# A change to a kernel

A Trainium2 kernel in raw Bass for eight cores. Each change is traced through the code before it is run; then its result is given, and at the end why.

## The inputs

The reference program's inputs, by name, type and shape, before any split over the cores:

~~~text
x: float32 [1, 16, 2048, 2048]
L0_conv_w: float32 [1, 16, 16]
L0_conv_qw1: float32 [1, 2048, 1, 2, 16]
L0_conv_qw2: float32 [1, 2048, 1, 2, 16]
L0_conv_kw1: float32 [1, 2048, 1, 2, 16]
L0_conv_kw2: float32 [1, 2048, 1, 2, 16]
L0_conv_qdd: float32 [1, 2048, 1, 16]
L0_conv_kdd: float32 [1, 2048, 1, 16]
L1_conv_qw1: float32 [1, 2048, 1, 2, 16]
L1_conv_qw2: float32 [1, 2048, 1, 2, 16]
L1_conv_kw1: float32 [1, 2048, 1, 2, 16]
L1_conv_kw2: float32 [1, 2048, 1, 2, 16]
L1_conv_qdd: float32 [1, 2048, 1, 16]
L1_conv_kdd: float32 [1, 2048, 1, 16]
L1_conv_w: float32 [1, 16, 16]
~~~

## The kernel

This version passes the check below.

~~~python
import itertools
from contextlib import ExitStack
import concourse.bass as bass
from concourse import mybir
ALU = mybir.AluOpType
ACT = mybir.ActivationFunctionType
AX = mybir.AxisListType
F32 = mybir.dt.float32
P = 128
LAYERS = 2
RANK = 2
CORES = 8
TB = 128
SB = 2
MATS = TB
BATCHES = TB // MATS
PIECES = 1
SIDE = 128
PAIRS = SIDE // SB
GROUP = 8
GROUPS = SIDE // GROUP
GROUP_PAIRS = GROUP // SB
STEP = 32
STEP_GROUPS = STEP // GROUP
STEP_PAIRS = STEP // SB
ROUNDS = SIDE // STEP
SLOTS = 3
RINGS = 2
K_SLOTS = 8
FIRSTS = RANK + 1
DEPTHS = {"dve": 3, "pool": 3}
WARMUPS = 20
PARTS = 2
EXTRA = 8
AHEAD = 5
LENT = 57
PHASES = (("k", 0), ("q", 0), ("q", 1), ("k", 1))
def build(nc, x, base, q_factors, k_factors, out):
    STRIPS, HALVES = x.shape[:2]
    M = base.shape[2]
    FACTORS = FIRSTS + RANK * M
    E = P // M
    BLOCKS = STRIPS // PAIRS
    PIECE = SIDE // E
    PIECE_PAIRS = PIECE // SB
    TILES = [(h, bl) for h in range(HALVES) for bl in range(BLOCKS)]
    STEPS = [(tile, p, r) for tile in range(len(TILES)) for p in range(len(PHASES)) for r in range(ROUNDS)]
    K_STEPS = [step for step, (_, p, _) in enumerate(STEPS) if PHASES[p][0] == "k"]
    assert x.shape[2] == 1 and TB == SIDE and STEP == 2 * PIECE
    early, late = range(PIECE), range(PIECE, STEP)
    items = {
        "dve": [("piece", (layer, bl)) for layer, bl in ((0, 0), (1, 0), (0, 1), (1, 1))],
        "pool": [("rows", (h, layer, r, those)) for h in range(HALVES) for layer in range(LAYERS)
                 for r in range(ROUNDS) for those in (early, late)],
    }
    SENT_STEPS = 2
    X_AT = (0, PAIRS + EXTRA)
    Y_AT = (PAIRS, EXTRA)
    AHEAD_CHUNKS = EXTRA // GROUP_PAIRS
    def falling(tile, p):
        return PHASES[p][0] == "k" and (tile + (p > 0)) % 2 == 1 and (tile, p) != (len(TILES) - 1, len(PHASES) - 1)
    def chunk(tile, p, b):
        return GROUPS - 1 - b if falling(tile, p) else b
    def in_order(step, slots):
        if falling(*STEPS[step][:2]):
            return range(STEP_GROUPS - slots.stop, STEP_GROUPS - slots.start)
        return slots
    def chunks_of(step):
        if step == 0:
            return [("dve", range(slot, slot + 1)) for slot in range(STEP_GROUPS)]
        tile, p, _ = STEPS[step - 1]
        if p % 2 == 0:
            return [("dve", in_order(step, slots)) for slots in (range(0, 2), range(2, 4))]
        chunks = [("act", range(0, 2)), ("pool", range(2, 3)), ("dve", range(3, 4))]
        if tile < BLOCKS:
            chunks = [("act", range(0, 3)), ("dve", range(3, 4))]
        return [(b, in_order(step, slots)) for b, slots in chunks]
    with ExitStack() as ctx:
        def sb(name, shape):
            return ctx.enter_context(nc.sbuf_tensor(name, shape, F32))
        def sem(name):
            return ctx.enter_context(nc.semaphore(name))
        region = sb("tile", [P, 2 * PAIRS + EXTRA, SIDE, SB])
        ring = sb("ring", [P, RINGS, STEP, M, E])
        q_table = sb("q_table", [P, LAYERS, ROUNDS, STEP, M])
        k_table = sb("k_table", [P, K_SLOTS, STEP, M])
        same_e = sb("same_e", [P, E])
        same_m = sb("same_m", [P, M])
        same_m_of_piece = sb("same_m_of_piece", [P, M])
        base_sb = sb("base_sb", [P, LAYERS, M])
        pool_factors = sb("pool_factors", [P, DEPTHS["pool"], PIECE, FACTORS])
        pool_diag = sb("pool_diag", [P, PIECE, M])
        def lend(first, *sizes):
            room = region[:, first:, :, :].rearrange("p a t w -> p (a t w)")
            ends = list(itertools.accumulate(sizes))
            return [room[:, end - size:end] for size, end in zip(sizes, ends)]
        columns = nc.dram_tensor("columns", [LAYERS, BLOCKS, E, M, PIECE * M], F32).ap()
        prod = ctx.enter_context(nc.psum_tensor("prod", [P, SLOTS, GROUP, P], F32))
        mask = ctx.enter_context(nc.psum_tensor("mask", [P, E], F32))
        idle = ctx.enter_context(nc.psum_tensor("idle", [P, PIECE * M], F32))
        to_all, first_factors, ident, warm = lend(PAIRS + LENT, E * P, PIECE * FACTORS, P, 1)
        *late_factors, dve_diag, pieces = lend(2 * PAIRS, *[PIECE * FACTORS] * 2, PIECE * M, 2 * PIECE * M)
        diags = {"dve": dve_diag.rearrange("p (r n) -> p r n", n=M), "pool": pool_diag}
        pieces = pieces.rearrange("p (i r n) -> p i r n", i=2, n=M)
        factors = {"dve": [f.rearrange("p (r f) -> p r f", f=FACTORS) for f in (first_factors, *late_factors)],
                   "pool": [pool_factors[:, i, :, :] for i in range(DEPTHS["pool"])]}
        def factors_of(b, i):
            return 1 if b == "dve" and i == DEPTHS[b] else i % DEPTHS[b]
        third = prod[:, SLOTS - 1, :, :].rearrange("p j t -> p (j t)")
        half_table, bank = PIECE * M, GROUP * P // 2
        sent_to = [idle[:, :half_table], third[:, :half_table],
                   third[:, bank:bank + half_table], third[:, bank + half_table:bank + 2 * half_table]]
        base_loaded = sem("base_loaded")
        x_loaded = [sem(f"x_loaded{c}") for c in range(GROUPS)]
        stored = [sem(f"stored{c}") for c in range(GROUPS)]
        factors_loaded = {b: [sem(f"{b}_factors_loaded{i}") for i in range(DEPTHS[b])] for b in items}
        ident_zero = sem("ident_zero")
        ident_ready = sem("ident_ready")
        masks_ready = sem("masks_ready")
        base_ready = sem("base_ready")
        warmed = sem("warmed")
        to_all_ready = sem("to_all_ready")
        sent = sem("sent")
        sent_copied = sem("sent_copied")
        multiplied_out = {b: sem(f"{b}_multiplied_out") for b in items}
        summed = {b: sem(f"{b}_summed") for b in items}
        built = {b: sem(f"{b}_built") for b in items}
        saved = [sem(f"saved{i}") for i in range(LAYERS * BLOCKS)]
        k_loaded = [sem(f"k_loaded{i}") for i in range(K_SLOTS)]
        filled = {b: [sem(f"{b}_filled{i}") for i in range(RINGS)] for b in ("dve", "act", "pool")}
        multiplied = sem("multiplied")
        act_evac = sem("act_evac")
        dve_evac = sem("dve_evac")
        part_multiplied = sem("part_multiplied")
        part_added = sem("part_added")
        def group(tile, p, b):
            return (tile * len(PHASES) + p) * GROUPS + b
        def evacuated(tile, p, b):
            return (act_evac, dve_evac)[p % 2], (tile * 2 + p // 2) * GROUPS + b + 1
        def filled_by(step, slot):
            b = next(b for b, slots in chunks_of(step) if slot in slots)
            before = sum(o == b for s in range(step % RINGS, step, RINGS) for o, _ in chunks_of(s))
            those = [slots for o, slots in chunks_of(step) if o == b]
            return filled[b][step % RINGS], before + next(i for i, slots in enumerate(those) if slot in slots) + 1
        def wait_spread(eng, step):
            for _, slots in chunks_of(step):
                eng.wait_ge(*filled_by(step, slots[0]))
        def built_by(b, kind, what):
            return built[b], items[b].index((kind, what)) + 1
        def k_slot(step):
            return K_STEPS.index(step) % K_SLOTS
        def k_loads(step):
            return K_STEPS.index(step) // K_SLOTS + (k_slot(step) >= SENT_STEPS)
        def table_of(step):
            tile, p, r = STEPS[step]
            kind, layer = PHASES[p]
            return k_table[:, k_slot(step), :, :] if kind == "k" else q_table[:, layer, r, :, :]
        def factor_dmas(b, i):
            return E if items[b][i][0] == "piece" else 1
        def factors_there(b, i):
            those = [o for o in range(i + 1) if factors_of(b, o) == factors_of(b, i)]
            return factors_loaded[b][factors_of(b, i)], sum(factor_dmas(b, o) for o in those) * 16
        def make(eng, b, i):
            kind, what = items[b][i]
            count = PIECE
            sums = i * (2 if kind == "rows" else 1)
            diag, factor = diags[b][:, :, :], factors[b][factors_of(b, i)]
            first = factor[:, :, :RANK].rearrange("p r (f o) -> p r f o", o=1).broadcast_to([P, count, RANK, M])
            of_diag = factor[:, :, RANK:FIRSTS].broadcast_to([P, count, M])
            second = factor[:, :, FIRSTS:].rearrange("p r (f n) -> p r f n", f=RANK)
            same = same_m_of_piece if kind == "piece" else same_m
            if kind == "piece":
                entries = pieces[:, i % 2, :, :]
            else:
                h, layer, r, those = what
                entries = q_table[:, layer, r, those.start:those.stop, :]
            eng.wait_ge(*factors_there(b, i))
            if i:
                eng.wait_ge(built[b], i)
            eng.tensor_tensor(diag, same[:, :].rearrange("p (o n) -> p o n", o=1).broadcast_to([P, count, M]),
                              of_diag, ALU.mult).then_inc(multiplied_out[b], 1)
            eng.tensor_tensor(second, second, first, ALU.mult).then_inc(multiplied_out[b], 1)
            if kind == "piece" and i >= 2:
                eng.wait_ge(saved[i - 2], 16)
                eng.wait_ge(sent, SENT_STEPS * 2)
            if kind == "rows":
                eng.wait_ge(base_ready, 1)
                eng.wait_ge(multiplied_out[b], i * 2 + 1)
                eng.tensor_tensor(diag, diag, base_sb[:, layer, :].rearrange("p (o n) -> p o n", o=1).broadcast_to(
                    [P, count, M]), ALU.add).then_inc(summed[b], 1)
                sums += 1
                if h:
                    wait_spread(eng, STEPS.index((h * BLOCKS - 1, PHASES.index(("q", layer)), r)))
            eng.wait_ge(multiplied_out[b], i * 2 + 2)
            eng.tensor_tensor(entries, second[:, :, 0, :], second[:, :, 1, :], ALU.add).then_inc(summed[b], 1)
            eng.wait_ge(summed[b], sums + 1)
            eng.tensor_tensor(entries, entries, diag, ALU.add).then_inc(built[b], 1)
        def ready_to_spread(eng, step, slots):
            tile, p, r = STEPS[step]
            if step >= RINGS:
                before = STEPS[step - RINGS]
                last = in_order(step - RINGS, slots)[-1]
                eng.wait_ge(multiplied, group(*before[:2], before[2] * STEP_GROUPS + last) + 1)
            if step == 0:
                eng.wait_ge(sent, slots[-1] * GROUP // PIECE + 1)
            elif step < SENT_STEPS:
                eng.wait_ge(sent_copied, step)
            elif PHASES[p][0] == "k":
                eng.wait_ge(k_loaded[k_slot(step)], k_loads(step) * 32)
            else:
                those = early if slots[-1] * GROUP < late.start else late
                eng.wait_ge(*built_by("pool", "rows", (TILES[tile][0], PHASES[p][1], r, those)))
        def matrices(slots):
            return slice(slots.start * GROUP, slots.stop * GROUP)
        def spread_e(step, slots, e):
            return ring[:, step % RINGS, matrices(slots), :, e], table_of(step)[:, matrices(slots), :]
        def spread_all(step, slots, of_e):
            shape, those = [P, len(slots) * GROUP, M, E], matrices(slots)
            table = table_of(step)[:, those, :]
            if step == 0:
                half = those.start // PIECE
                table = sent_to[half].rearrange("p (r n) -> p r n", n=M)[:, those.start - half * PIECE:
                                                                        those.stop - half * PIECE, :]
            return (ring[:, step % RINGS, those, :, :],
                    table.rearrange("p j (n o) -> p j n o", o=1).broadcast_to(shape),
                    of_e[:, :].rearrange("p (a b e) -> p a b e", a=1, b=1).broadcast_to(shape), ALU.mult)
        def tile_of(tile, p, b):
            kind, layer = PHASES[p]
            first = (Y_AT, X_AT)[layer][tile % 2]
            if kind == "k":
                first += chunk(tile, p, b) * GROUP_PAIRS
                return region[:, first:first + GROUP_PAIRS, :, :]
            return region[:, first:first + PAIRS, b * GROUP:(b + 1) * GROUP, :]
        def products(tile, p, b):
            v = prod[:, group(tile, p, b) % SLOTS, :, :]
            if PHASES[p][0] == "k":
                return v.rearrange("p (a w) t -> p a t w", w=SB)
            return v.rearrange("p t (a w) -> p a t w", w=SB)
        part_pairs = GROUP_PAIRS // PARTS
        def in_parts(tile, p, b):
            return group(tile, p, b) >= group(len(TILES), 0, 0) - SLOTS
        def parts_of(b):
            first = (b - (GROUPS - SLOTS)) * PARTS + 1
            return [(first + i, slice(i * part_pairs, (i + 1) * part_pairs)) for i in range(PARTS)]
        block = ctx.enter_context(nc.Block())
        def load_factors(eng, b, i, shares=range(E)):
            kind, what = items[b][i]
            before = [o for o in range(i) if factors_of(b, o) == factors_of(b, i)]
            if before:
                eng.wait_ge(built[b], before[-1] + 1)
            there, loaded = factors[b][factors_of(b, i)], factors_loaded[b][factors_of(b, i)]
            if kind == "rows":
                h, layer, r, those = what
                first = r * STEP + those.start
                eng.dma_start(there.rearrange("p r f -> p (r f)"),
                              q_factors[layer, h, 0][:, first * FACTORS:(first + PIECE) * FACTORS]
                              ).then_inc(loaded, 16)
            else:
                layer, bl = what
                for share in shares:
                    first = bl * PAIRS + share * PIECE_PAIRS
                    some = k_factors[layer, first:first + PIECE_PAIRS, 0, :, :].rearrange("a (m e) f -> e m a f", e=E)
                    eng.dma_start(there[share * M:(share + 1) * M, :, :].rearrange("p (a w) f -> p a (w f)", w=SB),
                                  some[0]).then_inc(loaded, 16)
        @block.sync
        def _(sp):
            def strips(of, tile, those):
                h, bl = TILES[tile]
                first = bl * PAIRS
                return of[first + those.start:first + those.stop, h, 0, :, :, :].rearrange("a p t w -> p a t w")
            def load_x(tile, b):
                c = chunk(tile, 0, b)
                those = slice(c * GROUP_PAIRS, (c + 1) * GROUP_PAIRS)
                first = X_AT[tile % 2] + those.start
                sp.dma_start(region[:, first:first + GROUP_PAIRS, :, :], strips(x, tile, those)
                             ).then_inc(x_loaded[b], 16)
            def store(tile, b):
                first = chunk(tile, 3, b) * GROUP_PAIRS
                if not in_parts(tile, 3, b):
                    sp.wait_ge(*evacuated(tile, 3, b))
                    sp.dma_start(strips(out, tile, slice(first, first + GROUP_PAIRS)), tile_of(tile, 3, b)
                                 ).then_inc(stored[b], 16)
                    return
                for n, part in parts_of(b):
                    sp.wait_ge(part_added, n)
                    sp.dma_start(strips(out, tile, slice(first + part.start, first + part.stop)),
                                 tile_of(tile, 3, b)[:, part, :, :]).then_inc(stored[b], 16)
            def save(n):
                layer, bl = items["dve"][n][1]
                sp.wait_ge(built["dve"], n + 1)
                sp.dma_start(columns[layer, bl].rearrange("e m f -> (e m) f"),
                             pieces[:, n % 2, :, :].rearrange("p r n -> p (r n)")).then_inc(saved[n], 16)
            def load_columns(i):
                step = K_STEPS[i]
                tile, p, r = STEPS[step]
                what = PHASES[p][1], TILES[tile][1]
                if i >= K_SLOTS:
                    wait_spread(sp, K_STEPS[i - K_SLOTS])
                sp.wait_ge(saved[items["dve"].index(("piece", what))], 16)
                for half in range(STEP // PIECE):
                    some = columns[what[0], what[1], (ROUNDS - 1 - r if falling(tile, p) else r) * (STEP // PIECE) + half]
                    sp.dma_start(k_table[:, i % K_SLOTS, half * PIECE:(half + 1) * PIECE, :].rearrange("p r n -> p (r n)"),
                                 some.rearrange("m (o f) -> m o f", o=1).broadcast_to([M, E, PIECE * M])
                                 ).then_inc(k_loaded[i % K_SLOTS], 16)
            def load_first_x(c):
                if c >= AHEAD:
                    sp.wait_ge(x_loaded[c - AHEAD], 16)
                load_x(0, c)
            load_factors(sp, "dve", 0, range(E // 2))
            for c in range(3):
                load_first_x(c)
            load_factors(sp, "pool", 0)
            sp.dma_start(base_sb[:, :, :], base.rearrange("l p n -> p l n")).then_inc(base_loaded, 16)
            save(0)
            load_first_x(3)
            load_first_x(4)
            load_columns(2)
            load_first_x(5)
            load_columns(3)
            load_factors(sp, "pool", 1)
            for c in range(6, GROUPS):
                load_first_x(c)
                if c in (9, 12):
                    load_factors(sp, "pool", c // 3 - 1)
            for i in range(4, 7):
                load_factors(sp, "pool", i)
            load_factors(sp, "dve", 1)
            load_factors(sp, "dve", 2)
            for i in range(7, 2 * LAYERS * ROUNDS):
                load_factors(sp, "pool", i)
            save(1)
            for i in range(K_SLOTS // 2, K_SLOTS):
                load_columns(i)
            load_factors(sp, "dve", 3)
            save(2)
            save(3)
            for step, (tile, p, r) in enumerate(STEPS):
                if p in (1, 2):
                    i = (2 * tile + p) * ROUNDS + r
                    if K_SLOTS <= i < len(K_STEPS):
                        load_columns(i)
                if p in (1, 2) and tile % BLOCKS == BLOCKS - 1 and tile + 1 < len(TILES):
                    for half in range(2):
                        load_factors(sp, "pool", ((TILES[tile + 1][0] * LAYERS + p - 1) * ROUNDS + r) * 2 + half)
                if p == 2 and r == ROUNDS - 1 and tile + 1 < len(TILES):
                    for b in range(AHEAD_CHUNKS):
                        if tile:
                            sp.wait_ge(stored[GROUPS - 1 - b], tile * 16)
                        load_x(tile + 1, b)
                if p == 3:
                    for b in range(r * STEP_GROUPS, (r + 1) * STEP_GROUPS):
                        if tile + 1 < len(TILES) and b + AHEAD_CHUNKS < GROUPS:
                            sp.wait_ge(multiplied, group(tile, p, b) + 1)
                            load_x(tile + 1, b + AHEAD_CHUNKS)
                        store(tile, b)
            for c in range(GROUPS):
                sp.wait_ge(stored[c], (len(TILES) + (PARTS - 1) * in_parts(len(TILES) - 1, 3, c)) * 16)
        @block.gpsimd
        def _(pool):
            pool.memset(ident[:, :], 0.0).then_inc(ident_zero, 1)
            pool.wait_ge(ident_zero, 1)
            pool.affine_select(out=ident[:, :], in_=ident[:, :], compare_op=ALU.not_equal, fill=1.0,
                               base=0, pattern=[[-1, P]], channel_multiplier=1).then_inc(ident_ready, 1)
            pool.wait_ge(masks_ready, 4)
            for i in range(len(items["pool"])):
                make(pool, "pool", i)
            for step in range(1, len(STEPS)):
                for b, slots in chunks_of(step):
                    if b == "pool":
                        ready_to_spread(pool, step, slots)
                        pool.tensor_tensor(*spread_all(step, slots, same_e)).then_inc(filled["pool"][step % RINGS], 1)
        @block.vector
        def _(dve):
            def spread(step):
                for b, slots in chunks_of(step):
                    if b == "dve":
                        ready_to_spread(dve, step, slots)
                        dve.tensor_tensor(*spread_all(step, slots, mask if step else same_e)).then_inc(filled["dve"][step % RINGS], 1)
            def evacuate(tile, p, b):
                there = tile_of(tile, p, b)
                if in_parts(tile, p, b):
                    for n, part in parts_of(b):
                        dve.wait_ge(part_multiplied, n)
                        dve.tensor_tensor(there[:, part, :, :], products(tile, p, b)[:, part, :, :],
                                          there[:, part, :, :], ALU.add).then_inc(part_added, 1)
                    return
                dve.wait_ge(multiplied, group(tile, p, b) + 1)
                dve.tensor_tensor(there, products(tile, p, b), there, ALU.add).then_inc(dve_evac, 1)
            dve.wait_ge(ident_ready, 1)
            dve.tensor_reduce(same_m[:, :], ident[:, :].rearrange("p (m e) -> p m e", e=E), AX.X, ALU.add
                              ).then_inc(masks_ready, 1)
            dve.tensor_reduce(same_e[:, :], ident[:, :].rearrange("p (m e) -> p e m", e=E), AX.X, ALU.add
                              ).then_inc(masks_ready, 1)
            dve.tensor_reduce(mask[:, :], ident[:, :].rearrange("p (m e) -> p e m", e=E), AX.X, ALU.add
                              ).then_inc(masks_ready, 1)
            dve.tensor_reduce(same_m_of_piece[:, :], ident[:, :].rearrange("p (e m) -> p m e", e=E), AX.X, ALU.add
                              ).then_inc(masks_ready, 1)
            dve.wait_ge(masks_ready, 4)
            dve.tensor_copy(to_all.rearrange("p (s e) -> p s e", e=E),
                            ident[:, :].rearrange("p (s o) -> p s o", o=1).broadcast_to([P, P, E])
                            ).then_inc(to_all_ready, 1)
            make(dve, "dve", 0)
            spread(0)
            dve.wait_ge(base_loaded, 16)
            dve.tensor_tensor(base_sb[:, :, :], base_sb[:, :, :],
                              same_m[:, :].rearrange("p (o n) -> p o n", o=1).broadcast_to([P, LAYERS, M]),
                              ALU.add).then_inc(base_ready, 1)
            for step, (tile, p, r) in enumerate(STEPS):
                if p % 2 == 0:
                    spread(step + 1)
                    if (tile, p) == (0, 2) and r < LAYERS * BLOCKS - 1:
                        make(dve, "dve", r + 1)
                    continue
                if r == 0:
                    dve.wait_ge(*evacuated(tile, p - 1, GROUPS - 1))
                for s in range(STEP_GROUPS):
                    evacuate(tile, p, r * STEP_GROUPS + s)
                    if s == 1 and step + 1 < len(STEPS):
                        spread(step + 1)
        @block.scalar
        def _(act):
            def spread(step):
                for b, slots in chunks_of(step):
                    if b == "act":
                        ready_to_spread(act, step, slots)
                        for e in range(E):
                            dst, src = spread_e(step, slots, e)
                            last = act.activation(dst, src, ACT.Copy, scale=same_e[:, e:e + 1])
                        last.then_inc(filled["act"][step % RINGS], 1)
            def evacuate(tile, p, b):
                if p == 0 and tile and b >= AHEAD_CHUNKS:
                    act.wait_ge(stored[b - AHEAD_CHUNKS], tile * 16)
                if group(tile, p, b) == LENT // GROUP_PAIRS:
                    act.wait_ge(built["dve"], 1)
                    act.wait_ge(sent, SENT_STEPS * 2)
                act.wait_ge(multiplied, group(tile, p, b) + 1)
                act.activation(tile_of(tile, p, b), products(tile, p, b), ACT.Copy).then_inc(act_evac, 1)
            load_factors(act, "dve", 0, range(E // 2, E))
            act.wait_ge(masks_ready, 4)
            act.activation(warm[:, :], same_e[:, :1], ACT.Copy).then_inc(warmed, 1)
            act.wait_ge(warmed, 1)
            act.wait_ge(sent, SENT_STEPS * 2)
            act.activation(k_table[:, 1, :, :].rearrange("p r n -> p (r n)"), third[:, bank:bank + 2 * half_table], ACT.Copy
                           ).then_inc(sent_copied, 1)
            for step, (tile, p, r) in enumerate(STEPS):
                if p % 2 == 0:
                    for s in range(STEP_GROUPS):
                        evacuate(tile, p, r * STEP_GROUPS + s)
                elif step + 1 < len(STEPS):
                    spread(step + 1)
        @block.tensor
        def _(pe):
            pe.wait_ge(ident_ready, 1)
            for j in range(WARMUPS):
                pe.matmul(idle[:, :P], ident[:, :], ident[:, :], start=True, stop=True)
            def send(step):
                if step == 0:
                    pe.wait_ge(to_all_ready, 1)
                    pe.wait_ge(*built_by("dve", "piece", (0, 0)))
                for half in range(2):
                    share = step * 2 + half
                    pe.matmul(sent_to[share], to_all[:, share * P:(share + 1) * P],
                              pieces[:, 0, :, :].rearrange("p r n -> p (r n)"),
                              start=True, stop=True).then_inc(sent, 1)
            send(0)
            for step, (tile, p, r) in enumerate(STEPS):
                kind, layer = PHASES[p]
                first = (X_AT, Y_AT)[layer][tile % 2]
                src = region[:, first:first + PAIRS, :, :]
                for s in range(STEP_GROUPS):
                    b = r * STEP_GROUPS + s
                    g = group(tile, p, b)
                    slot = in_order(step, range(s, s + 1))[0]
                    if s in [in_order(step, slots)[0] for _, slots in chunks_of(step)]:
                        pe.wait_ge(*filled_by(step, slot))
                    if g >= SLOTS:
                        pe.wait_ge(*evacuated(*divmod((g - SLOTS) // GROUPS, len(PHASES)), (g - SLOTS) % GROUPS))
                    if p == 0:
                        pe.wait_ge(x_loaded[b], tile * 16 + 16)
                    if p == 2:
                        pe.wait_ge(*evacuated(tile, 1, b))
                    if g == 1:
                        send(1)
                    if g == SLOTS - 1:
                        pe.wait_ge(*filled_by(0, STEP_GROUPS - 1))
                        pe.wait_ge(sent_copied, 1)
                    for j in range(GROUP):
                        at = chunk(tile, p, b) * GROUP + j
                        cols = src[:, at // SB, :, at % SB] if kind == "k" else src[:, :, at, :]
                        last = pe.matmul(prod[:, g % SLOTS, j, :], ring[:, step % RINGS, slot * GROUP + j, :, :].rearrange(
                            "p n e -> p (n e)"), cols, start=True, stop=True)
                        if in_parts(tile, p, b) and (j + 1) % (part_pairs * SB) == 0:
                            last.then_inc(part_multiplied, 1)
                    if not in_parts(tile, p, b):
                        last.then_inc(multiplied, 1)
def kernel(**inputs):
    import numpy as np
    import concourse.bacc as bacc
    from concourse.bass_utils import run_bass_kernel_spmd
    _, M, T, S = inputs["x"].shape
    E = P // M
    HALVES = T // E // TB
    STRIPS = S // CORES // SB
    arrays = [{} for _ in range(CORES)]
    nc = bacc.Bacc("TRN2", target_bir_lowering=False, num_devices=1)
    def dram(name, every):
        for core, a in enumerate(every):
            arrays[core][name] = a
        return nc.dram_tensor(name, every[0].shape, F32, kind="ExternalInput").ap()
    def layers(part):
        return np.stack([np.asarray(inputs[f"L{l}_conv_{part}"]) for l in range(LAYERS)]).squeeze()
    def own(a):
        return [np.ascontiguousarray(c) for c in a]
    xs = np.asarray(inputs["x"]).reshape(M, E, HALVES, BATCHES, MATS, CORES, STRIPS, SB)
    x = dram("x_tiles", own(xs.transpose(5, 6, 2, 3, 0, 1, 4, 7).reshape(CORES, STRIPS, HALVES, BATCHES, P, MATS, SB)))
    base = dram("base", [np.repeat(layers("w"), E, axis=1)] * CORES)
    def factors(kind):
        first = np.concatenate([layers(kind + "w1"), layers(kind + "dd")[:, :, None]], axis=2)
        second = layers(kind + "w2")
        first = first.transpose(3, 0, 1, 2)
        second = np.broadcast_to(second.reshape(1, *second.shape[:2], RANK * M), (*first.shape[:3], RANK * M))
        return np.concatenate([first, second], axis=3)
    q = factors("q").reshape(M, LAYERS, E, HALVES, PIECES, -1).transpose(1, 3, 4, 0, 2, 5)
    q_factors = dram("q_factors", [np.ascontiguousarray(q).reshape(LAYERS, HALVES, PIECES, P, -1)] * CORES)
    k = factors("k").reshape(M, LAYERS, CORES, STRIPS, PIECES, -1).transpose(2, 1, 3, 4, 0, 5)
    k_factors = dram("k_factors", own(np.repeat(k, E, axis=4)))
    out = nc.dram_tensor("out_tiles", x.shape, F32, kind="ExternalOutput").ap()
    build(nc, x, base, q_factors, k_factors, out)
    r = run_bass_kernel_spmd(nc, arrays, core_ids=list(range(CORES)))
    ys = np.stack([r.results[c]["out_tiles"] for c in range(CORES)])
    ys = ys.reshape(CORES, STRIPS, HALVES, BATCHES, M, E, MATS, SB).transpose(4, 5, 2, 3, 6, 0, 1, 7)
    return np.ascontiguousarray(ys).reshape(1, M, T, S)
~~~

## The check

Each version is built for the chip and then run in the instruction-level simulator with its race detector on. The run must end, and the outputs must be finite and agree with the reference within bounds. A version can fail by a data race, a semaphore race, a deadlock, NaN or inf, wrong values, a read of memory that it has not written, or a refusal by the build. The simulator fills memory that was never written with NaN and refuses most reads of bytes that still belong to an earlier tile.

## Change 1, to the kernel above

~~~diff
--- before.py
+++ after.py
@@ -6,7 +6,9 @@
 ACT = mybir.ActivationFunctionType
 AX = mybir.AxisListType
 F32 = mybir.dt.float32
-P = 128
+P = 64
+FULL = 128
+SIDES = FULL // P
 LAYERS = 2
 RANK = 2
 CORES = 8
@@ -20,6 +22,8 @@
 GROUP = 8
 GROUPS = SIDE // GROUP
 GROUP_PAIRS = GROUP // SB
+GROUP_ROWS = GROUP // SIDES
+HALF = SIDE // SIDES
 STEP = 32
 STEP_GROUPS = STEP // GROUP
 STEP_PAIRS = STEP // SB
@@ -31,26 +35,27 @@
 DEPTHS = {"dve": 3, "pool": 3}
 WARMUPS = 20
 PARTS = 2
-EXTRA = 8
+EXTRA = 24
 AHEAD = 5
-LENT = 57
 PHASES = (("k", 0), ("q", 0), ("q", 1), ("k", 1))
 def build(nc, x, base, q_factors, k_factors, out):
     STRIPS, HALVES = x.shape[:2]
     M = base.shape[2]
     FACTORS = FIRSTS + RANK * M
     E = P // M
+    ALL_E = SIDES * E
     BLOCKS = STRIPS // PAIRS
-    PIECE = SIDE // E
+    BANDS = HALVES // SIDES
+    PIECE = SIDE // ALL_E
     PIECE_PAIRS = PIECE // SB
-    TILES = [(h, bl) for h in range(HALVES) for bl in range(BLOCKS)]
+    TILES = [(h, bl) for h in range(BANDS) for bl in range(BLOCKS)]
     STEPS = [(tile, p, r) for tile in range(len(TILES)) for p in range(len(PHASES)) for r in range(ROUNDS)]
     K_STEPS = [step for step, (_, p, _) in enumerate(STEPS) if PHASES[p][0] == "k"]
     assert x.shape[2] == 1 and TB == SIDE and STEP == 2 * PIECE
     early, late = range(PIECE), range(PIECE, STEP)
     items = {
         "dve": [("piece", (layer, bl)) for layer, bl in ((0, 0), (1, 0), (0, 1), (1, 1))],
-        "pool": [("rows", (h, layer, r, those)) for h in range(HALVES) for layer in range(LAYERS)
+        "pool": [("rows", (h, layer, r, those)) for h in range(BANDS) for layer in range(LAYERS)
                  for r in range(ROUNDS) for those in (early, late)],
     }
     SENT_STEPS = 2
@@ -80,34 +85,32 @@
             return ctx.enter_context(nc.sbuf_tensor(name, shape, F32))
         def sem(name):
             return ctx.enter_context(nc.semaphore(name))
-        region = sb("tile", [P, 2 * PAIRS + EXTRA, SIDE, SB])
-        ring = sb("ring", [P, RINGS, STEP, M, E])
-        q_table = sb("q_table", [P, LAYERS, ROUNDS, STEP, M])
-        k_table = sb("k_table", [P, K_SLOTS, STEP, M])
-        same_e = sb("same_e", [P, E])
-        same_m = sb("same_m", [P, M])
-        same_m_of_piece = sb("same_m_of_piece", [P, M])
-        base_sb = sb("base_sb", [P, LAYERS, M])
-        pool_factors = sb("pool_factors", [P, DEPTHS["pool"], PIECE, FACTORS])
-        pool_diag = sb("pool_diag", [P, PIECE, M])
-        def lend(first, *sizes):
-            room = region[:, first:, :, :].rearrange("p a t w -> p (a t w)")
-            ends = list(itertools.accumulate(sizes))
-            return [room[:, end - size:end] for size, end in zip(sizes, ends)]
-        columns = nc.dram_tensor("columns", [LAYERS, BLOCKS, E, M, PIECE * M], F32).ap()
-        prod = ctx.enter_context(nc.psum_tensor("prod", [P, SLOTS, GROUP, P], F32))
-        mask = ctx.enter_context(nc.psum_tensor("mask", [P, E], F32))
-        idle = ctx.enter_context(nc.psum_tensor("idle", [P, PIECE * M], F32))
-        to_all, first_factors, ident, warm = lend(PAIRS + LENT, E * P, PIECE * FACTORS, P, 1)
-        *late_factors, dve_diag, pieces = lend(2 * PAIRS, *[PIECE * FACTORS] * 2, PIECE * M, 2 * PIECE * M)
+        region = sb("tile", [FULL, 2 * PAIRS + EXTRA, SIDE, SB])
+        ring = sb("ring", [FULL, RINGS, STEP, M, E])
+        q_table = sb("q_table", [FULL, LAYERS, ROUNDS, STEP, M])
+        k_table = sb("k_table", [FULL, K_SLOTS, STEP, M])
+        same_e = sb("same_e", [FULL, E])
+        same_m = sb("same_m", [FULL, M])
+        same_m_of_piece = sb("same_m_of_piece", [FULL, M])
+        base_sb = sb("base_sb", [FULL, LAYERS, M])
+        pool_factors = sb("pool_factors", [FULL, DEPTHS["pool"], PIECE, FACTORS])
+        pool_diag = sb("pool_diag", [FULL, PIECE, M])
+        columns = nc.dram_tensor("columns", [LAYERS, BLOCKS, M, ALL_E, PIECE * M], F32).ap()
+        prod = ctx.enter_context(nc.psum_tensor("prod", [FULL, SLOTS, SIDES, GROUP * SIDE // SIDES], F32))
+        mask = ctx.enter_context(nc.psum_tensor("mask", [FULL, E], F32))
+        idle = ctx.enter_context(nc.psum_tensor("idle", [FULL, PIECE * M], F32))
+        room = region[:, 2 * PAIRS:, :, :].rearrange("p a t w -> p (a t w)")
+        sizes = [SENT_STEPS * 2 * FULL, FULL, 1, PIECE * M, 2 * PIECE * M] + [PIECE * FACTORS] * DEPTHS["dve"]
+        ends = list(itertools.accumulate(sizes))
+        to_all, ident, warm, dve_diag, pieces, *dve_factors = [room[:, end - size:end] for size, end in zip(sizes, ends)]
         diags = {"dve": dve_diag.rearrange("p (r n) -> p r n", n=M), "pool": pool_diag}
         pieces = pieces.rearrange("p (i r n) -> p i r n", i=2, n=M)
-        factors = {"dve": [f.rearrange("p (r f) -> p r f", f=FACTORS) for f in (first_factors, *late_factors)],
+        factors = {"dve": [f.rearrange("p (r f) -> p r f", f=FACTORS) for f in dve_factors],
                    "pool": [pool_factors[:, i, :, :] for i in range(DEPTHS["pool"])]}
         def factors_of(b, i):
             return 1 if b == "dve" and i == DEPTHS[b] else i % DEPTHS[b]
-        third = prod[:, SLOTS - 1, :, :].rearrange("p j t -> p (j t)")
-        half_table, bank = PIECE * M, GROUP * P // 2
+        third = prod[:, SLOTS - 1, :, :].rearrange("p a f -> p (a f)")
+        half_table, bank = PIECE * M, GROUP * SIDE // 2
         sent_to = [idle[:, :half_table], third[:, :half_table],
                    third[:, bank:bank + half_table], third[:, bank + half_table:bank + 2 * half_table]]
         base_loaded = sem("base_loaded")
@@ -156,7 +159,8 @@
             kind, layer = PHASES[p]
             return k_table[:, k_slot(step), :, :] if kind == "k" else q_table[:, layer, r, :, :]
         def factor_dmas(b, i):
-            return E if items[b][i][0] == "piece" else 1
+            kind, what = items[b][i]
+            return ALL_E if kind == "piece" else SIDES * (1, SIDES)[what[1]]
         def factors_there(b, i):
             those = [o for o in range(i + 1) if factors_of(b, o) == factors_of(b, i)]
             return factors_loaded[b][factors_of(b, i)], sum(factor_dmas(b, o) for o in those) * 16
@@ -165,8 +169,8 @@
             count = PIECE
             sums = i * (2 if kind == "rows" else 1)
             diag, factor = diags[b][:, :, :], factors[b][factors_of(b, i)]
-            first = factor[:, :, :RANK].rearrange("p r (f o) -> p r f o", o=1).broadcast_to([P, count, RANK, M])
-            of_diag = factor[:, :, RANK:FIRSTS].broadcast_to([P, count, M])
+            first = factor[:, :, :RANK].rearrange("p r (f o) -> p r f o", o=1).broadcast_to([FULL, count, RANK, M])
+            of_diag = factor[:, :, RANK:FIRSTS].broadcast_to([FULL, count, M])
             second = factor[:, :, FIRSTS:].rearrange("p r (f n) -> p r f n", f=RANK)
             same = same_m_of_piece if kind == "piece" else same_m
             if kind == "piece":
@@ -177,7 +181,7 @@
             eng.wait_ge(*factors_there(b, i))
             if i:
                 eng.wait_ge(built[b], i)
-            eng.tensor_tensor(diag, same[:, :].rearrange("p (o n) -> p o n", o=1).broadcast_to([P, count, M]),
+            eng.tensor_tensor(diag, same[:, :].rearrange("p (o n) -> p o n", o=1).broadcast_to([FULL, count, M]),
                               of_diag, ALU.mult).then_inc(multiplied_out[b], 1)
             eng.tensor_tensor(second, second, first, ALU.mult).then_inc(multiplied_out[b], 1)
             if kind == "piece" and i >= 2:
@@ -187,7 +191,7 @@
                 eng.wait_ge(base_ready, 1)
                 eng.wait_ge(multiplied_out[b], i * 2 + 1)
                 eng.tensor_tensor(diag, diag, base_sb[:, layer, :].rearrange("p (o n) -> p o n", o=1).broadcast_to(
-                    [P, count, M]), ALU.add).then_inc(summed[b], 1)
+                    [FULL, count, M]), ALU.add).then_inc(summed[b], 1)
                 sums += 1
                 if h:
                     wait_spread(eng, STEPS.index((h * BLOCKS - 1, PHASES.index(("q", layer)), r)))
@@ -215,7 +219,7 @@
         def spread_e(step, slots, e):
             return ring[:, step % RINGS, matrices(slots), :, e], table_of(step)[:, matrices(slots), :]
         def spread_all(step, slots, of_e):
-            shape, those = [P, len(slots) * GROUP, M, E], matrices(slots)
+            shape, those = [FULL, len(slots) * GROUP, M, E], matrices(slots)
             table = table_of(step)[:, those, :]
             if step == 0:
                 half = those.start // PIECE
@@ -230,12 +234,13 @@
             if kind == "k":
                 first += chunk(tile, p, b) * GROUP_PAIRS
                 return region[:, first:first + GROUP_PAIRS, :, :]
-            return region[:, first:first + PAIRS, b * GROUP:(b + 1) * GROUP, :]
+            there = region[:, first:first + PAIRS, :, :].rearrange("p k (a r) w -> p a k r w", a=SIDES)
+            return there[:, :, :, b * GROUP_ROWS:(b + 1) * GROUP_ROWS, :].rearrange("p a k r w -> p a k (r w)")
         def products(tile, p, b):
             v = prod[:, group(tile, p, b) % SLOTS, :, :]
             if PHASES[p][0] == "k":
-                return v.rearrange("p (a w) t -> p a t w", w=SB)
-            return v.rearrange("p t (a w) -> p a t w", w=SB)
+                return v.rearrange("p a (r k w) -> p k (a r) w", k=GROUP_PAIRS, w=SB)
+            return v.rearrange("p a (k c) -> p a k c", c=GROUP_ROWS * SB)
         part_pairs = GROUP_PAIRS // PARTS
         def in_parts(tile, p, b):
             return group(tile, p, b) >= group(len(TILES), 0, 0) - SLOTS
@@ -243,7 +248,7 @@
             first = (b - (GROUPS - SLOTS)) * PARTS + 1
             return [(first + i, slice(i * part_pairs, (i + 1) * part_pairs)) for i in range(PARTS)]
         block = ctx.enter_context(nc.Block())
-        def load_factors(eng, b, i, shares=range(E)):
+        def load_factors(eng, b, i, shares=range(ALL_E)):
             kind, what = items[b][i]
             before = [o for o in range(i) if factors_of(b, o) == factors_of(b, i)]
             if before:
@@ -251,10 +256,18 @@
             there, loaded = factors[b][factors_of(b, i)], factors_loaded[b][factors_of(b, i)]
             if kind == "rows":
                 h, layer, r, those = what
-                first = r * STEP + those.start
-                eng.dma_start(there.rearrange("p r f -> p (r f)"),
-                              q_factors[layer, h, 0][:, first * FACTORS:(first + PIECE) * FACTORS]
-                              ).then_inc(loaded, 16)
+                first = (r * STEP + those.start) // SIDES * FACTORS
+                some = q_factors[layer, h * SIDES:(h + 1) * SIDES, 0].rearrange("h p (b f) -> h p b f", b=SIDES)
+                some = some[:, :, :, first:first + PIECE // SIDES * FACTORS].rearrange("h p b (g f) -> h p b g f", g=PIECE // GROUP)
+                there = there.rearrange("p (g b r) f -> p b g (r f)", b=SIDES, r=GROUP_ROWS)
+                for half in range(SIDES):
+                    if layer == 0:
+                        eng.dma_start(there[:, half, :, :], some[:, :, half, :, :].rearrange("h p g f -> (h p) g f")
+                                      ).then_inc(loaded, 16)
+                        continue
+                    for side in range(SIDES):
+                        eng.dma_start(there[side * P:(side + 1) * P, half, :, :], some[half, :, side, :, :]
+                                      ).then_inc(loaded, 16)
             else:
                 layer, bl = what
                 for share in shares:
@@ -267,7 +280,8 @@
             def strips(of, tile, those):
                 h, bl = TILES[tile]
                 first = bl * PAIRS
-                return of[first + those.start:first + those.stop, h, 0, :, :, :].rearrange("a p t w -> p a t w")
+                return of[first + those.start:first + those.stop, h * SIDES:(h + 1) * SIDES, 0, :, :, :].rearrange(
+                    "a h p t w -> (h p) a t w")
             def load_x(tile, b):
                 c = chunk(tile, 0, b)
                 those = slice(c * GROUP_PAIRS, (c + 1) * GROUP_PAIRS)
@@ -288,7 +302,7 @@
             def save(n):
                 layer, bl = items["dve"][n][1]
                 sp.wait_ge(built["dve"], n + 1)
-                sp.dma_start(columns[layer, bl].rearrange("e m f -> (e m) f"),
+                sp.dma_start(columns[layer, bl].rearrange("m s f -> s m f"),
                              pieces[:, n % 2, :, :].rearrange("p r n -> p (r n)")).then_inc(saved[n], 16)
             def load_columns(i):
                 step = K_STEPS[i]
@@ -297,20 +311,23 @@
                 if i >= K_SLOTS:
                     wait_spread(sp, K_STEPS[i - K_SLOTS])
                 sp.wait_ge(saved[items["dve"].index(("piece", what))], 16)
-                for half in range(STEP // PIECE):
-                    some = columns[what[0], what[1], (ROUNDS - 1 - r if falling(tile, p) else r) * (STEP // PIECE) + half]
-                    sp.dma_start(k_table[:, i % K_SLOTS, half * PIECE:(half + 1) * PIECE, :].rearrange("p r n -> p (r n)"),
-                                 some.rearrange("m (o f) -> m o f", o=1).broadcast_to([M, E, PIECE * M])
+                first = (ROUNDS - 1 - r if falling(tile, p) else r) * (STEP // PIECE)
+                some = columns[what[0], what[1], :, first:first + STEP // PIECE, :].rearrange("m s f -> m (s f)")
+                for side in range(SIDES):
+                    sp.dma_start(k_table[side * P:(side + 1) * P, i % K_SLOTS, :, :].rearrange("p r n -> p (r n)"),
+                                 some.rearrange("m (o f) -> m o f", o=1).broadcast_to([M, E, STEP * M])
                                  ).then_inc(k_loaded[i % K_SLOTS], 16)
             def load_first_x(c):
                 if c >= AHEAD:
                     sp.wait_ge(x_loaded[c - AHEAD], 16)
                 load_x(0, c)
-            load_factors(sp, "dve", 0, range(E // 2))
+            load_factors(sp, "dve", 0, range(ALL_E // 2))
             for c in range(3):
                 load_first_x(c)
             load_factors(sp, "pool", 0)
-            sp.dma_start(base_sb[:, :, :], base.rearrange("l p n -> p l n")).then_inc(base_loaded, 16)
+            for side in range(SIDES):
+                sp.dma_start(base_sb[side * P:(side + 1) * P, :, :], base.rearrange("l p n -> p l n")
+                             ).then_inc(base_loaded, 16)
             save(0)
             load_first_x(3)
             load_first_x(4)
@@ -342,11 +359,15 @@
                 if p in (1, 2) and tile % BLOCKS == BLOCKS - 1 and tile + 1 < len(TILES):
                     for half in range(2):
                         load_factors(sp, "pool", ((TILES[tile + 1][0] * LAYERS + p - 1) * ROUNDS + r) * 2 + half)
-                if p == 2 and r == ROUNDS - 1 and tile + 1 < len(TILES):
+                if p in (1, 2) and tile + 1 < len(TILES):
                     for b in range(AHEAD_CHUNKS):
-                        if tile:
+                        if not tile and (p, r) == (2, ROUNDS - 1):
+                            sp.wait_ge(saved[2], 16)
+                            sp.wait_ge(saved[3], 16)
+                            load_x(1, b)
+                        elif tile and b == (p - 1) * ROUNDS + r:
                             sp.wait_ge(stored[GROUPS - 1 - b], tile * 16)
-                        load_x(tile + 1, b)
+                            load_x(tile + 1, b)
                 if p == 3:
                     for b in range(r * STEP_GROUPS, (r + 1) * STEP_GROUPS):
                         if tile + 1 < len(TILES) and b + AHEAD_CHUNKS < GROUPS:
@@ -360,7 +381,7 @@
             pool.memset(ident[:, :], 0.0).then_inc(ident_zero, 1)
             pool.wait_ge(ident_zero, 1)
             pool.affine_select(out=ident[:, :], in_=ident[:, :], compare_op=ALU.not_equal, fill=1.0,
-                               base=0, pattern=[[-1, P]], channel_multiplier=1).then_inc(ident_ready, 1)
+                               base=0, pattern=[[-1, FULL]], channel_multiplier=1).then_inc(ident_ready, 1)
             pool.wait_ge(masks_ready, 4)
             for i in range(len(items["pool"])):
                 make(pool, "pool", i)
@@ -387,23 +408,25 @@
                 dve.wait_ge(multiplied, group(tile, p, b) + 1)
                 dve.tensor_tensor(there, products(tile, p, b), there, ALU.add).then_inc(dve_evac, 1)
             dve.wait_ge(ident_ready, 1)
-            dve.tensor_reduce(same_m[:, :], ident[:, :].rearrange("p (m e) -> p m e", e=E), AX.X, ALU.add
+            dve.tensor_reduce(same_m[:, :], ident[:, :].rearrange("p (i m e) -> p m i e", i=SIDES, e=E), AX.XY, ALU.add
                               ).then_inc(masks_ready, 1)
             dve.tensor_reduce(same_e[:, :], ident[:, :].rearrange("p (m e) -> p e m", e=E), AX.X, ALU.add
                               ).then_inc(masks_ready, 1)
             dve.tensor_reduce(mask[:, :], ident[:, :].rearrange("p (m e) -> p e m", e=E), AX.X, ALU.add
                               ).then_inc(masks_ready, 1)
-            dve.tensor_reduce(same_m_of_piece[:, :], ident[:, :].rearrange("p (e m) -> p m e", e=E), AX.X, ALU.add
+            dve.tensor_reduce(same_m_of_piece[:, :], ident[:, :].rearrange("p (s m) -> p m s", m=M), AX.X, ALU.add
                               ).then_inc(masks_ready, 1)
             dve.wait_ge(masks_ready, 4)
-            dve.tensor_copy(to_all.rearrange("p (s e) -> p s e", e=E),
-                            ident[:, :].rearrange("p (s o) -> p s o", o=1).broadcast_to([P, P, E])
-                            ).then_inc(to_all_ready, 1)
+            for side in range(SIDES):
+                some = ident[:, :SENT_STEPS * 2 * M].rearrange("p (s m o) -> p s m o", m=M, o=1)
+                there = to_all.rearrange("p (s i n) -> p s i n", i=SIDES, n=P)[:, :, side, :]
+                dve.tensor_copy(there.rearrange("p s (m e) -> p s m e", e=E),
+                                some.broadcast_to([FULL, SENT_STEPS * 2, M, E])).then_inc(to_all_ready, 1)
             make(dve, "dve", 0)
             spread(0)
-            dve.wait_ge(base_loaded, 16)
+            dve.wait_ge(base_loaded, SIDES * 16)
             dve.tensor_tensor(base_sb[:, :, :], base_sb[:, :, :],
-                              same_m[:, :].rearrange("p (o n) -> p o n", o=1).broadcast_to([P, LAYERS, M]),
+                              same_m[:, :].rearrange("p (o n) -> p o n", o=1).broadcast_to([FULL, LAYERS, M]),
                               ALU.add).then_inc(base_ready, 1)
             for step, (tile, p, r) in enumerate(STEPS):
                 if p % 2 == 0:
@@ -430,12 +453,9 @@
             def evacuate(tile, p, b):
                 if p == 0 and tile and b >= AHEAD_CHUNKS:
                     act.wait_ge(stored[b - AHEAD_CHUNKS], tile * 16)
-                if group(tile, p, b) == LENT // GROUP_PAIRS:
-                    act.wait_ge(built["dve"], 1)
-                    act.wait_ge(sent, SENT_STEPS * 2)
                 act.wait_ge(multiplied, group(tile, p, b) + 1)
                 act.activation(tile_of(tile, p, b), products(tile, p, b), ACT.Copy).then_inc(act_evac, 1)
-            load_factors(act, "dve", 0, range(E // 2, E))
+            load_factors(act, "dve", 0, range(ALL_E // 2, ALL_E))
             act.wait_ge(masks_ready, 4)
             act.activation(warm[:, :], same_e[:, :1], ACT.Copy).then_inc(warmed, 1)
             act.wait_ge(warmed, 1)
@@ -452,14 +472,14 @@
         def _(pe):
             pe.wait_ge(ident_ready, 1)
             for j in range(WARMUPS):
-                pe.matmul(idle[:, :P], ident[:, :], ident[:, :], start=True, stop=True)
+                pe.matmul(idle[:, :FULL], ident[:, :], ident[:, :], start=True, stop=True)
             def send(step):
                 if step == 0:
-                    pe.wait_ge(to_all_ready, 1)
+                    pe.wait_ge(to_all_ready, SIDES)
                     pe.wait_ge(*built_by("dve", "piece", (0, 0)))
                 for half in range(2):
                     share = step * 2 + half
-                    pe.matmul(sent_to[share], to_all[:, share * P:(share + 1) * P],
+                    pe.matmul(sent_to[share], to_all[:, share * FULL:(share + 1) * FULL],
                               pieces[:, 0, :, :].rearrange("p r n -> p (r n)"),
                               start=True, stop=True).then_inc(sent, 1)
             send(0)
@@ -485,10 +505,20 @@
                         pe.wait_ge(*filled_by(0, STEP_GROUPS - 1))
                         pe.wait_ge(sent_copied, 1)
                     for j in range(GROUP):
-                        at = chunk(tile, p, b) * GROUP + j
-                        cols = src[:, at // SB, :, at % SB] if kind == "k" else src[:, :, at, :]
-                        last = pe.matmul(prod[:, g % SLOTS, j, :], ring[:, step % RINGS, slot * GROUP + j, :, :].rearrange(
-                            "p n e -> p (n e)"), cols, start=True, stop=True)
+                        mat = ring[:, step % RINGS, slot * GROUP + j, :, :].rearrange("p n e -> p (n e)")
+                        for half in range(SIDES) if kind == "k" else [j // GROUP_ROWS]:
+                            for side in range(SIDES):
+                                here, other = (slice(i * P, (i + 1) * P) for i in (side, half))
+                                there = prod[other, g % SLOTS, side, :]
+                                if kind == "k":
+                                    at = chunk(tile, p, b) * GROUP + j
+                                    some = src[here, at // SB, half * HALF:(half + 1) * HALF, at % SB]
+                                    there = there.rearrange("p (r j) -> p r j", j=GROUP)[:, :, j]
+                                else:
+                                    at = b * GROUP_ROWS + j % GROUP_ROWS
+                                    some = src[here, :, half * HALF + at, :]
+                                    there = there.rearrange("p (k r w) -> p k r w", r=GROUP_ROWS, w=SB)[:, :, j % GROUP_ROWS, :]
+                                last = pe.matmul(there, mat[here, :], some, start=True, stop=True)
                         if in_parts(tile, p, b) and (j + 1) % (part_pairs * SB) == 0:
                             last.then_inc(part_multiplied, 1)
                     if not in_parts(tile, p, b):
~~~

### Trace

1. The diff in order.
- Constants: P becomes 64 with FULL=128 and SIDES=2. EXTRA goes 8→24, LENT goes away, and GROUP_ROWS=4, HALF=64.
- Shapes: M=16 and E=4 (from `STEP == 2 * PIECE`), ALL_E=8, PIECE=16, BANDS=HALVES/2.
- Buffers: ring is halved, `columns` is relaid, and `prod` becomes [128,3,2,512]. All lent buffers move to region pair 128 onward.
- `factor_dmas`: 8 for pieces, 2 or 4 for rows. `tile_of` and `products` get new views.
- DMAs: row factors, strips, save, load_columns and base (now two DMAs) change.
- `load_x` ahead is, for tiles after the first, spread over phases 1 and 2, behind waits on `stored`.
- Masks, `to_all` (two increments), ACT waits removed, and 64x64 tiled matmuls.

2. SBUF in bytes: region 152·1024=155648; ring, q_table and k_table 16384 each=49152; masks and base 16+64+64+128=272; pool_factors 3·16·35·4=6720; pool_diag 1024. The total is 212816, against about 208 KiB. Padding same_e to 32 bytes gives 212832, which still fits. PSUM: prod takes 12288 bytes, six banks, leaving two for mask and idle.

3. Is the lent room large enough? 512+128+1+256+512+3·560=3089 floats, against 24·256=6144. It spans pairs 128 to 140. Tile 0 uses X 0..63 and Y 64..127, so nothing meets it. The removed LENT waits guarded an overlap with tile 0's Y that no longer exists.

4. When does tile 1 overwrite the room? `load_x(1, b)`, b=0..5, lands at 88+4(15-b)=148..128. SP first waits `saved[2]` and `saved[3]`. Those follow all four DVE pieces, and piece 2 itself waited for `sent` at 4, so ident, to_all and the factors are finished with.

5. Masks and send. same_e gives p%4; same_m sums i and e; same_m_of_piece gives p%16. `to_all` column (share, side, m, e) is one at row share·16+m. The matmul thus copies piece rows to both partition halves. PE waits `to_all_ready` at SIDES=2, matching two copies.

6. Do layouts agree through the phases? X keeps band side on the partition half and t on the free axis. A matmul reads `here`=side and writes `other`=half, into bank side. Y therefore holds the t half on partitions and band side·64+r on the free axis. Phase q0 needs table[side, half]=factors(band side, t half), as the layer 0 DMA `some[:, :, half]` supplies. Layer 1 supplies `some[half, :, side]`, the exchanged order that reading Y needs. Phase k1 exchanges back, so `strips` stores the right halves.

7. View arithmetic: k products `(r k w)` have r stride 8, and 64·8=512 joins the bank stride, so `(a r)` merges. PE writes element r·8+j with j=2k+w, which agrees. q writes (k, r, w), and tile_of's a,k,(r w) agrees. Outputs hold 64 or 128 columns within one bank.

8. Do two row tiles share a bank? `prod[other, g % SLOTS, side, :]`: the input rows are `side` and the bank is also `side`. Different row tiles take different banks, and column tiles share a bank on disjoint partitions. The PSUM page permits this.

9. DMA counts: layer 0 rows 2·16, layer 1 rows 4·16, base 2·16, k_loads·32 for two side DMAs. Each matches its wait. `save` writes columns as (s, m) rows, and load_columns reads 512 contiguous floats per m.

10. Ring and region reuse for tile 1: Y1 chunk b=6 lies at 60..63, over X0 chunk 15, which is `stored[0]` since tile 0 phase 3 falls. ACT waits stored[b-6]. X1 b=6 lies at 124, over Y0 chunk 15, read by group (0,3,0), and SP waits for that.

11. The moved ahead-loads for later tiles: `elif tile and b == (p - 1) * ROUNDS + r`. At (1,1,0), b=0, SP waits `stored[15]` at 16 and loads X2 chunk 0 to pairs 0..3. The data there is tile 0's stored chunk 0, so bytes are safe. The DMA increments `x_loaded[0]`, from 32 to 48.

12. Is that increment ordered after PE's wait `x_loaded[0]` ≥ 32 at (1,0,0)? SP's waits up to there: load_columns(12) waits the spread of K_STEPS[4], which is (0,3,0). Pool factors 16 and 17 wait for items 13 and 14. stored[15] covers group (0,3,15). PE reaches the x_loaded wait only after group (0,3,15). Nothing orders that wait before the third load.

13. Other trips: at (1,1,1), factor 19 waits for item 16, whose make waits for the spread of (1,1,0), so b=1 is ordered. At (2,1,r) no pool factors load. load_columns(20+r) waits K_STEPS[12+r]=(1,3,r), and stored[15-b] covers tile 1. Thus b=0..3 are all unordered against PE's wait for 48 in tile 2 phase 0. With tile 2's and tile 3's loads on one semaphore, increments of either may meet 48, unless the waits on `stored` order them. The DMA page warns of exactly this for two DMAs sharing a semaphore in flight. The old placement at (2, 3) followed a wait on the spread of (tile,0,3), which covered its two chunks.

14. The final parts: tile 3 phase 3, b=13..15. PE increments `part_multiplied` after j=3, and DVE reads part 0. Part 0 is columns r·8+0..3 in both banks, while PE writes j=4..7 at r·8+4..7 in the same banks and quadrants. Formerly j 0..3 filled one bank and 4..7 the other. This is a PSUM bank conflict between PE and DVE, with no wait between.

15. Weighing: values and layouts trace correctly, and space fits. Two possible ordering faults remain. The x_loaded overlap is met from tile 1 and, on all four chunks, in tile 2. The bank conflict comes only in the last three groups. The forecast is a semaphore race on x_loaded first, with the bank conflict as the next candidate.

Verdict before the run: it fails with a semaphore race (chance of passing: 17 in 100).

### Result

The version failed with a data race.

~~~text
PsumBankConflict: PSUM bank conflict (core 0): DVE READ(prod) and the earlier PE WRITE(prod) both use PSUM bank 2, partitions 0-31, and nothing orders them: the earlier instruction is PE instruction #6101 and engine DVE is only synchronized with PE instructions through #6088.
Prior Instruction I-8794 :  PE Matmult out=[dt.float32@prod_set+1031:[[3072, 64], [8, 64]]] in=[dt.float32@tile_set+20225:[[38912, 64], [2, 64]], dt.float32@ring_set+3008:[[4096, 64], [1, 64]]] start_tensor_calc=True stop_tensor_calc=True tile_size=(64, 64) tile_position=(0, 0) 
Current Instruction I-1671 : DVE TensorTensor wait:S[part_multiplied]>=1 out=[dt.float32@tile_set+35840:[[38912, 128], [1, 512]]] in=[dt.float32@prod_set+1024:[[3072, 128], [2, 2], [8, 128], [1, 2]], dt.float32@tile_set+35840:[[38912, 128], [1, 512]]] op=AluOpType.add  update:S[part_added]++1
~~~

## Trying a fix

Step 14: I-1671 is group (3,3,13)'s first DVE add, behind `part_multiplied` ≥ 1; I-8794 is its j=7 matmul, writing bank 2 at 1031. Both banks hold both parts, so each add needs the group's second count. Steps 12 and 13's `x_loaded` ordering is mended too.

~~~diff
--- before.py
+++ after.py
@@ -368,4 +368,5 @@
                         elif tile and b == (p - 1) * ROUNDS + r:
                             sp.wait_ge(stored[GROUPS - 1 - b], tile * 16)
+                            sp.wait_ge(multiplied, group(tile, 0, b) + 1)
                             load_x(tile + 1, b)
                 if p == 3:
@@ -402,5 +403,5 @@
                 if in_parts(tile, p, b):
                     for n, part in parts_of(b):
-                        dve.wait_ge(part_multiplied, n)
+                        dve.wait_ge(part_multiplied, parts_of(b)[-1][0])
                         dve.tensor_tensor(there[:, part, :, :], products(tile, p, b)[:, part, :, :],
                                           there[:, part, :, :], ALU.add).then_inc(part_added, 1)
~~~

Counts 2, 4 and 6 come after j=7 of groups 13, 14 and 15, so PE has left both banks before DVE reads them; later groups use other slots. The new SP wait puts each ahead-load after PE's `x_loaded` wait for the current tile. PE reaches that product from loads SP has already issued, so no cycle forms. The remaining risk is wrong values or an ordering fault that the stop concealed. Chance of passing: 84 in 100.

The patched version passed the check.

The run confirms that waiting for counts 2, 4 and 6 clears the bank conflict; the version was not run on a chip. It cures that fault but gives up the overlap of each group's first add with PE's j=4..7; parting by side, in PE, DVE and the stores together, could keep it. The `multiplied` wait was not tested alone, so its need is unproven. For tile 1's b=1..5 it repeats an order that step 13's waits already give.

## Why change 1 failed

The deciding rule is the Trainium skill's PSUM page: a PE write and a VectorE access in one bank and quadrant at once raise `PSUM_COLLISION`, even at disjoint columns. By that page, a colliding read on a chip mostly returns wrong data, and the run completes with status 1004. Before the change, j=0..3 filled one bank and j=4..7 the next, so the early count after j=3 released a bank that PE had left.

The trace in hindsight. Step 14 found the real cause. Step 15 ranked it second, merely because it comes in the last groups, although it needs no unusual timing: DVE reads as soon as `part_multiplied` reaches 1, while PE still has 16 matmuls of the group to finish.

Step 15 put first the overlap of `x_loaded` increments that steps 12 and 13 describe, so its forecast and the verdict of a semaphore race were false. The failing run stopped near its end with no report there. An increment is also safe when it is ordered after the increments that a wait counts. The DMA page has each engine's count land after that engine's earlier writes, so the waits on `stored`, whose DMAs were issued after the loads in question, may give that order. Read again, no printed wait orders PE's wait for 32 before `load_x(2, 0)`, or its waits for 48 before tile 3's early loads.

Step 13 stopped at b=0..3, but b=4 and 5 are likewise not ordered after PE's waits: `load_columns(24)` and `load_columns(25)` wait only for the spreads of (2,0,0) and (2,0,1), which need only tile 1's products. In the patched version the wait for `group(tile, 0, b) + 1` covers all six chunks, since PE's matmuls of that group come after its `x_loaded` wait.

To carry over. When a PSUM layout changes, recheck every mid-group semaphore: list the banks and quadrants of the part being accessed and of the matmuls that may still be running, because disjoint columns of one bank and quadrant do not separate PE from VectorE or ScalarE.
